# Combine stage rewritten: smaller batches, all expert outputs held on chip, result summed into the residual buffer

A Trainium2 kernel in raw Bass, reviewed for correctness before it was run.

## The reference

~~~python
import numpy as np
import jax
import jax.numpy as jnp
def _softmax(x, axis=-1):
    return jax.nn.softmax(x, axis=axis)
def _gelu(x):
    return jax.nn.gelu(x, approximate=True)
def _silu(x):
    return jax.nn.silu(x)
def _sigmoid(x):
    return jax.nn.sigmoid(x)
def _layernorm(x, axis=-1, eps=1e-05):
    m = jnp.mean(x, axis=axis, keepdims=True)
    v = jnp.var(x, axis=axis, keepdims=True)
    return (x - m) / jnp.sqrt(v + eps)
def _scatter_add(tgt, idx, src, axis=0):
    return tgt.at[idx].add(src)
def _segment_sum(src, seg, n):
    return jax.ops.segment_sum(src, seg, n)
kernel_name = 'mk_adj_ffn_d1_adj_r2_e1c5f3'
def setup_inputs(seed: int=0):
    np.random.seed(seed)
    _w = jnp.asarray
    def _rec_inputs():
        import jax
        import jax.numpy as jnp
        _gk = jax.random.key(seed)
        x = -0.0002928 + 1 * jax.random.normal(jax.random.fold_in(_gk, 1), (4096, 256), jnp.float32)
        _w = (1.0 + jnp.arange(4096, dtype=jnp.float32)) ** (-0.5)
        _w = _w / _w.mean()
        _pij = jnp.clip(0.000976562 * _w[:, None] * _w[None, :], 0.0, 1.0)
        _a = jax.random.uniform(jax.random.fold_in(_gk, 2), (4096, 4096)) < _pij
        _a = jnp.logical_or(_a, jnp.eye(4096, dtype=bool))
        _af = _a.astype(jnp.float32)
        _af = _af * jax.random.uniform(jax.random.fold_in(_gk, 3), (4096, 4096), jnp.float32, 0.05, 1)
        adj = _af
        return (x, adj)
    x, adj = _rec_inputs()
    def _L0_gnn_setup():
        import jax, jax.numpy as jnp
        import numpy as np
        N = 4096
        IN_C = 256
        OUT_C = 256
        key = jax.random.key(seed)
        k1, k2, k3 = jax.random.split(key, 3)
        x = jax.random.normal(k1, (N, IN_C), dtype=jnp.float32)
        adj = jax.random.uniform(k2, (N, N), dtype=jnp.float32)
        w = jax.random.uniform(k3, (IN_C, OUT_C), dtype=jnp.float32)
        return {'x': x, 'adj': adj, 'w': w}
    _L0_gnn_all = _L0_gnn_setup()
    _L0_gnn_in = {k: v for k, v in _L0_gnn_all.items() if k in ('w',)}
    del _L0_gnn_all
    def _L0_ffn_setup():
        import jax, jax.numpy as jnp
        import numpy as np
        B, S, H, E, K = (8, 2048, 256, 8, 2)
        key = jax.random.key(seed)
        ks = jax.random.split(key, 7)
        s_h = 1.0 / np.sqrt(H)
        s_2h = 1.0 / np.sqrt(2 * H)
        return {'x': jax.random.normal(ks[0], (B, S, H), dtype=jnp.float32), 'gate_w': jax.random.uniform(ks[1], (H, E), minval=-s_h, maxval=s_h, dtype=jnp.float32), 'gate_b': jax.random.uniform(ks[2], (E,), minval=-s_h, maxval=s_h, dtype=jnp.float32), 'w1': jax.random.uniform(ks[3], (E, H, 2 * H), minval=-s_h, maxval=s_h, dtype=jnp.float32), 'b1': jax.random.uniform(ks[4], (E, 2 * H), minval=-s_h, maxval=s_h, dtype=jnp.float32), 'w2': jax.random.uniform(ks[5], (E, 2 * H, H), minval=-s_2h, maxval=s_2h, dtype=jnp.float32), 'b2': jax.random.uniform(ks[6], (E, H), minval=-s_2h, maxval=s_2h, dtype=jnp.float32)}
    _L0_ffn_all = _L0_ffn_setup()
    _L0_ffn_in = {k: v for k, v in _L0_ffn_all.items() if k in ('gate_w', 'gate_b', 'w1', 'b1', 'w2', 'b2')}
    del _L0_ffn_all
    return {'x': x, 'adj': adj, 'L0_gnn_w': _L0_gnn_in['w'], 'L0_ffn_gate_w': _L0_ffn_in['gate_w'], 'L0_ffn_gate_b': _L0_ffn_in['gate_b'], 'L0_ffn_w1': _L0_ffn_in['w1'], 'L0_ffn_b1': _L0_ffn_in['b1'], 'L0_ffn_w2': _L0_ffn_in['w2'], 'L0_ffn_b2': _L0_ffn_in['b2']}
def reference(x, adj, L0_gnn_w, L0_ffn_gate_w, L0_ffn_gate_b, L0_ffn_w1, L0_ffn_b1, L0_ffn_w2, L0_ffn_b2):
    import jax
    import jax.numpy as jnp
    def _L0_gnn_ref(x, adj, w):
        import jax, jax.numpy as jnp
        import numpy as np
        N = 4096
        IN_C = 256
        OUT_C = 256
        A = adj + jnp.eye(adj.shape[0], dtype=adj.dtype)
        deg = jnp.sum(A, axis=1)
        d_inv_sqrt = jax.lax.rsqrt(deg)
        A_hat = A * d_inv_sqrt[:, None] * d_inv_sqrt[None, :]
        mm_1 = A_hat @ x
        return jax.nn.elu(mm_1 @ w)
    def _L0_ffn_ref(x, gate_w, gate_b, w1, b1, w2, b2):
        import jax, jax.numpy as jnp
        import numpy as np
        B, S, H, E, K = (8, 2048, 256, 8, 2)
        logits = jnp.einsum('bsh,he->bse', x, gate_w) + gate_b
        topk_vals, topk_idx = jax.lax.top_k(logits, K)
        topk_weights = jax.nn.softmax(topk_vals, axis=-1)
        mask = jax.nn.one_hot(topk_idx, E, dtype=topk_weights.dtype)
        weights = jnp.einsum('bske,bsk->bse', mask, topk_weights)
        h = jax.nn.relu(jnp.einsum('bsh,ehf->bsef', x, w1) + b1)
        expert_out = jnp.einsum('bsef,efh->bseh', h, w2) + b2
        return jnp.einsum('bseh,bse->bsh', expert_out, weights)
    x = x + _L0_gnn_ref(_layernorm(x, axis=-1), adj, L0_gnn_w)
    x = x + _L0_ffn_ref(_layernorm(x, axis=-1)[None], L0_ffn_gate_w, L0_ffn_gate_b, L0_ffn_w1, L0_ffn_b1, L0_ffn_w2, L0_ffn_b2)[0]
    return x
_drawn_inputs = setup_inputs
def setup_inputs(seed=0):
    import zlib
    import numpy as np
    out = dict(_drawn_inputs(seed))
    spreads = {}
    factors = {'L0_ffn_gate_b': 3.717, 'L0_ffn_b1': 8.0, 'L0_ffn_b2': 7.128}
    for name, (base, spread) in spreads.items():
        noise = np.random.default_rng([zlib.crc32(name.encode()), seed]).standard_normal(out[name].shape)
        drawn = base * np.exp(spread * noise) if base else spread * noise
        out[name] = jnp.asarray(drawn.astype(out[name].dtype))
    for name, factor in factors.items():
        out[name] = (out[name] * factor).astype(out[name].dtype)
    return out
~~~

## The kernel before

This version passed the check below.

Parts that the change does not touch are left out, as marked.

~~~python
from contextlib import ExitStack
import concourse.bass as bass
from concourse import mybir
F32 = mybir.dt.float32
F32R = mybir.dt.float32r
BF16 = mybir.dt.bfloat16
I32 = mybir.dt.int32
U32 = mybir.dt.uint32
ALU = mybir.AluOpType
ACT = mybir.ActivationFunctionType
AX = mybir.AxisListType
P = 128
N = 4096
C = 256
KC = C // P
NT = N // P
BW = 512
SUB = BW // P
NB = N // BW
NPAIR = NB // 2
PT = 2 * SUB
RING = 4
EARLY = 6
SUM_LAG = 3
YT = 2
NY = NT // YT
EPS = 1e-5
E = 8
F = 512
KF = F // P
SLOTS = 2 * NT + E - 1
PAD_ROW = 2 * N
FAR = 3.0e38
CW = 2 * NT
WIDTHS = dict(ident=P, before=P, lane=P, tile=SLOTS, expert=E, step=NT, column=CW, row=1)
DEG, BOTH, PROD = "deg", "both", "prod"
# ... lines 37 to 60 left out
def const_slices():
    at, out = 0, {}
    for name, width in WIDTHS.items():
        out[name] = slice(at, at + width)
        at += width
    return out, at
# ... lines 67 to 96 left out
def graph_layer(nc, ctx, x, adj, adj_rows, w, gate_w, gate_b, const, rows, consts, at_const, acc, lg,
# ... lines 98 to 102 left out
    def sb(name, shape, dt=F32):
        return ctx.enter_context(nc.sbuf_tensor(name, shape, dt))
    def ps(name, shape):
        return ctx.enter_context(nc.psum_tensor(name, shape, F32))
    def sem(name):
        return ctx.enter_context(nc.semaphore(name))
# ... lines 109 to 200 left out
    BP = PT // YT
# ... lines 202 to 206 left out
    def n_sums(t):
        return max(b.n_deg + 1 for b in every if b.kind == DEG and b.ip == t)
    block = ctx.enter_context(nc.Block())
    @block.sync
    def _(sp):
        def load_x(t):
            sp.dma_start(acc[:, t * PT:(t + 1) * PT, :], x_pair[t]).then_inc(x_loaded[t], 16)
        def store_rows(pair):
            for q in range(BP):
# ... lines 216 to 254 left out
    def _(pool):
# ... lines 256 to 289 left out
        for b in range(NY - BP):
            pool.wait_ge(xe_loaded[b % 2], 16 * (b // 2 + 1))
            pool.wait_ge(e_ready, b + 1)
            for n in range(b * YT, (b + 1) * YT):
                last = pool.tensor_scalar(acc[:, n, :], acc[:, n, :], 0.0, dinv[:, n:n + 1], ALU.max, ALU.mult)
            last.then_inc(relu_made, 1)
            pool.wait_ge(relu_made, b + 1)
            a = acc[:, b * YT:(b + 1) * YT, :].rearrange(flat)
            pool.tensor_tensor(a, a, xe[b % 2], ALU.add).then_inc(relu_added, 1)
            if b + 2 < NY - BP:
# ... lines 300 to 303 left out
    def _(act):
        def xt_high_part(b):
            act.wait_ge(xt_made, b + 1)
            if b >= 2:
                act.wait_ge(y_made, b - 1)
            act.activation(xtr[:, b % 2, :], ps_x[:, b % 2, :], ACT.Copy).then_inc(xt_high, 1)
        def y_high_part(b):
            act.wait_ge(y_made, b + 1)
            act.activation(zr[:, b * YT:(b + 1) * YT, :].rearrange(flat), ps_y[:, b % 2, :],
                           ACT.Copy).then_inc(y_high, 1)
        def a_high_part(b):
            act.wait_ge(raw_loaded[b.slot], 16 * b.load)
            if b.n_prod >= 2:
                act.wait_ge(block_done, b.n_prod - 1)
            act.activation(ar[:, b.n_prod % 2, :, :], raw[:, b.slot, :, :], ACT.Copy).then_inc(a_high, 1)
        def sum_rows(b):
            if b.halved:
# ... lines 321 to 323 left out
            for k in range(2):
                tile = b.ip * PT + b.s * 2 + k
                half = raw[:, b.slot, 2 * k:2 * k + (1 if b.halved else 2), :]
                last = act.activation(half, half, ACT.Copy, accum_out=sum_a[:, tile, b.jp:b.jp + 1])
            last.then_inc(summed_a, 1)
        def degree_root(t):
            act.wait_ge(deg_inv, t + 1)
            act.activation(rs[:, 1, :], rs[:, 0, :], ACT.Sqrt).then_inc(deg_root, 1)
        def z_high_part(t):
            act.wait_ge(dinv_ready, t + 1)
            for i in range(PT):
                n = t * PT + i
                last = act.activation(zr[:, n, :], z[:, i, :], ACT.Copy, scale=dinv[:, n:n + 1])
                if i % SUB == SUB - 1:
                    last.then_inc(z_high, 1)
        def exps(b):
# ... lines 340 to 343 left out
            for i in range(YT):
                n = b * YT + i
                last = act.activation(e[:, i * C:(i + 1) * C], acc[:, n, :], ACT.Exp, scale=dinv[:, n:n + 1])
            last.then_inc(e_ready, 1)
        def row_root(pair, inv, root):
            act.wait_ge(inv, pair + 1)
            act.activation(rs[:, 1, :], rs[:, 0, :], ACT.Sqrt).then_inc(root, 1)
        def turned_rows(pair, batches):
            for q in batches:
                b = pair * BP + q
                act.wait_ge(xh_turned, b + 1)
                if pair:
                    act.wait_ge(logits_made, b - BP + 1)
                act.activation(xht[q], ps_x[:, q % 2, :], ACT.Copy).then_inc(xht_ready, 1)
        act.wait_ge(w_loaded, 16)
        act.activation(wr[:, :, :], w_raw[:, :, :], ACT.Copy).then_inc(w_high, 1)
        first = list(steps[0][0])
        row_root(0, var_inv, var_root)
# ... lines 362 to 408 left out
    def _(dve):
        chain = Chain(dve, v_step)
        step = chain.step
        def newton(out, a, r, tmp, ready=None):
            step(dve.tensor_tensor(tmp, r, r, ALU.mult))
            step(dve.tensor_tensor(tmp, tmp, a, ALU.mult))
            step(dve.tensor_scalar(tmp, tmp, -0.5, 1.5, ALU.mult, ALU.add))
            last = dve.tensor_tensor(out, r, tmp, ALU.mult)
            if ready:
                last.then_inc(ready, 1)
            else:
                step(last)
        def statistics(t, tiles):
            for i in tiles:
                last = dve.bn_stats(stats[:, i, :], acc[:, t * PT + i, :])
            return last
        def variances(t, inv):
# ... lines 426 to 433 left out
        def normalise(b):
            dve.wait_ge(rstd_ready, b // BP + 1)
            for i in range(b * YT, (b + 1) * YT):
                last = dve.tensor_scalar(acc[:, i, :], acc[:, i, :], mv[:, i, 0:1], rstd[:, i:i + 1],
                                         ALU.subtract, ALU.mult)
            last.then_inc(xn_ready, 1)
        def xt_low_part(b):
# ... lines 441 to 443 left out
        def y_low_part(b):
            dve.wait_ge(y_high, b + 1)
            rows_ = slice(b * YT, (b + 1) * YT)
            dve.tensor_tensor(zl[:, rows_, :].rearrange(flat), ps_y[:, b % 2, :],
                              zr[:, rows_, :].rearrange(flat).bitcast(F32), ALU.subtract).then_inc(y_low, 1)
# ... lines 449 to 467 left out
        def add_strip():
# ... lines 469 to 472 left out
            strips[0] += 1
            out = acc[:, b.i * SUB:(b.i + 1) * SUB, :]
            if b.kind == BOTH and b.jp == 0:
                dve.tensor_copy(out, ps_prod[:, b.strip, :, :]).then_inc(acc_added, 1)
# ... lines 477 to 487 left out
        def z_whole(t):
            pair = slice(t * PT, (t + 1) * PT)
            if t:
                dve.wait_ge(z_added, t)
# ... lines 492 to 502 left out
        def z_low_part(t):
            for half in range(2):
                dve.wait_ge(z_high, 2 * t + half + 1)
                for i in range(half * SUB, (half + 1) * SUB):
                    n = t * PT + i
                    last = dve.scalar_tensor_tensor(zl[:, n, :], z[:, i, :], dinv[:, n:n + 1],
                                                    zr[:, n, :].bitcast(F32), ALU.mult, ALU.subtract)
                last.then_inc(z_low, 1)
        def add_z(t):
            if strips[0]:
                dve.wait_ge(acc_added, strips[0])
            for i in range(PT):
                n = t * PT + i
                if t:
                    last = dve.scalar_tensor_tensor(acc[:, n, :], z[:, i, :], dinv[:, n:n + 1], acc[:, n, :],
                                                    ALU.mult, ALU.add)
                else:
                    last = dve.tensor_scalar(acc[:, n, :], z[:, i, :], dinv[:, n:n + 1], None, ALU.mult)
            last.then_inc(z_added, 1)
            dve.wait_ge(z_added, t + 1)
        def x2(b):
            a = acc[:, b * YT:(b + 1) * YT, :].rearrange(flat)
            e = ee[b % 2]
            if b < NY - BP:
# ... lines 527 to 531 left out
        def relu_x(b):
            a = acc[:, b * YT:(b + 1) * YT, :].rearrange(flat)
            dve.wait_ge(e_ready, b + 1)
            for n in range(b * YT, (b + 1) * YT):
                last = dve.tensor_scalar(acc[:, n, :], acc[:, n, :], 0.0, dinv[:, n:n + 1], ALU.max, ALU.mult)
            step(last)
            dve.tensor_tensor(a, a, x_end[:, b % BP, :], ALU.add).then_inc(relu_end, 1)
        def normalise_rows(pair):
            dve.wait_ge(rstd_ready, NPAIR + pair + 1)
            for q in range(BP):
# ... lines 542 to 545 left out
                for i in range(YT):
                    n = b * YT + i
                    last = dve.tensor_scalar(xh[q][:, i * C:(i + 1) * C], acc[:, n, :], mv[:, n, 0:1],
                                             rstd[:, n:n + 1], ALU.subtract, ALU.mult)
                last.then_inc(xh_ready, 1)
        def variances2(pair):
# ... lines 552 to 637 left out
    def _(pe):
        def transposes(b):
# ... lines 640 to 642 left out
            for i in range(YT):
                for k in range(KC):
                    at_ = (i * KC + k) * P
                    last = pe.transpose(ps_x[:, b % 2, at_:at_ + P], acc[:, b * YT + i, k * P:(k + 1) * P], ident)
            last.then_inc(xt_made, 1)
        def y_tiles(b):
# ... lines 649 to 746 left out
class Weights:
    COUNT = 2 * E
    def __init__(self, nc, ctx, w1, w2):
# ... lines 750 to 752 left out
        self.loaded = [ctx.enter_context(nc.semaphore(f"weights_loaded{n}")) for n in range(self.COUNT)]
        self.high_ready = ctx.enter_context(nc.semaphore("weights_high_ready"))
        self.low_ready = ctx.enter_context(nc.semaphore("weights_low_ready"))
    def tensor(self, name, chunks, width):
        return self.ctx.enter_context(self.nc.sbuf_tensor(name, [P, E, chunks, width], F32R))
# ... lines 758 to 764 left out
    def high_part(self, act, n, buffer):
        act.wait_ge(self.loaded[n], 16)
        act.activation(self.parts(n)[0], buffer, ACT.Copy).then_inc(self.high_ready, 1)
    def low_part(self, pool, n, buffer):
        high, low = self.parts(n)
        pool.wait_ge(self.high_ready, n + 1)
        pool.tensor_tensor(low, buffer, high.bitcast(F32), ALU.subtract).then_inc(self.low_ready, 1)
def route(nc, ctx, weights, b1, consts, at, lg, wts, ids, dst, tile_expert, b1a, b1_loaded):
    def sb(name, shape, dt=F32):
        return ctx.enter_context(nc.sbuf_tensor(name, shape, dt))
    def ps(name, shape):
        return ctx.enter_context(nc.psum_tensor(name, shape, F32))
    def sem(name):
        return ctx.enter_context(nc.semaphore(name))
    STAGES = 4
    stage = [b1a[:, 2 * k:2 * k + 2, :].rearrange("p e f -> p (e f)") for k in range(STAGES)]
    GROUP = 8
# ... lines 782 to 819 left out
    def K(name):
        return consts[:, at[name]]
    block = ctx.enter_context(nc.Block())
    @block.gpsimd
    def _(pool):
# ... lines 825 to 839 left out
    def _(act):
# ... lines 841 to 843 left out
        for g in range(CW // GROUP):
# ... lines 845 to 847 left out
            if g >= 2:
                act.wait_ge(hot_used, g - 1)
            act.activation(hot_q[:, g % 2, :, 1, :], equal[:, g % 2], ACT.Copy, scale=K("row")
                           ).then_inc(row_ready, 1)
        for n in matrices:
            weights.high_part(act, n, stage[n % STAGES])
    @block.vector
    def _(dve):
# ... lines 856 to 865 left out
        def pick(src, top, hot):
            step(dve.tensor_reduce(top, src, AX.X, ALU.max))
            step(dve.tensor_tensor(cand[:, :, :], src, over_e(top), ALU.is_equal))
            step(dve.scalar_tensor_tensor(cand[:, :, :], cand[:, :, :], -float(E), idx, ALU.mult, ALU.add))
            step(dve.tensor_reduce(col[:, 7, :], cand[:, :, :], AX.X, ALU.min))
            step(dve.tensor_tensor(hot, cand[:, :, :], over_e(col[:, 7, :]), ALU.is_equal))
        pick(lg[:, :, :], col[:, 0, :], hot1[:, :, :])
        step(dve.scalar_tensor_tensor(l2[:, :, :], hot1[:, :, :], -FAR, lg[:, :, :], ALU.mult, ALU.add))
        pick(l2[:, :, :], col[:, 1, :], hot2[:, :, :])
        dve.tensor_tensor(col[:, 2, :], col[:, 1, :], col[:, 0, :], ALU.subtract).then_inc(diff_ready, 1)
        dve.tensor_tensor(mask[:, :, :], hot1[:, :, :], hot2[:, :, :], ALU.add).then_inc(mask_ready, 1)
        dve.wait_ge(exp_ready, 1)
        step(dve.tensor_scalar(col[:, 4, :], col[:, 3, :], 1.0, None, ALU.add))
        step(dve.reciprocal(wts[:, 0, :], col[:, 4, :]))
        step(dve.tensor_tensor(wts[:, 1, :], wts[:, 0, :], col[:, 3, :], ALU.mult))
        dve.wait_ge(counts_ready, 1)
        dve.wait_ge(ones2_set, 3)
        step(dve.tensor_copy(tot[:, :, :], ps_tot[:, :, :].rearrange("p t e -> p e t")))
        step(dve.tensor_tensor_scan(incl[:, :, :].rearrange("p e t -> p (e t)"),
                                    keep[:, :, :].rearrange("p e t -> p (e t)"),
                                    tot[:, :, :].rearrange("p e t -> p (e t)"), 0.0, ALU.mult, ALU.add))
        rows_e = incl[:, :, NT - 1:NT].broadcast_to([P, E, NT])
        full = cand[:, :, :].rearrange("p t e -> p (t e)").rearrange("p (e t) -> p e t", e=E)
        step(dve.tensor_tensor(full, rows_e, K("step").unsqueeze(1).broadcast_to([P, E, NT]), ALU.is_gt))
        step(dve.tensor_reduce(ex[:, 0, :], full, AX.X, ALU.add))
        step(dve.tensor_tensor_scan(ex[:, 1, :], ones[:, 0:E], ex[:, 0, :], 0.0, ALU.mult, ALU.add))
        step(dve.tensor_tensor(ex[:, 2, :], ex[:, 1, :], ex[:, 0, :], ALU.subtract))
        step(dve.tensor_scalar(ex[:, 3, :], ex[:, 2, :], float(P), None, ALU.mult))
        step(dve.tensor_tensor(incl[:, :, :], incl[:, :, :], tot[:, :, :], ALU.subtract))
        step(dve.tensor_tensor(incl[:, :, :], incl[:, :, :], ex[:, 3, :].unsqueeze(2).broadcast_to([P, E, NT]),
                               ALU.add))
        step(dve.tensor_tensor(l2[:, :, :], ps_cnt[:, :, :], incl[:, :, :].rearrange("p e t -> p t e"), ALU.add))
        for k, hot in enumerate((hot1, hot2)):
            step(dve.tensor_tensor(cand[:, :, :], hot[:, :, :], l2[:, :, :], ALU.mult))
            step(dve.tensor_reduce(pos[:, k * NT:(k + 1) * NT], cand[:, :, :], AX.X, ALU.add))
        step(dve.tensor_copy(pos_i[:, 0, :], pos[:, :]))
        step(dve.tensor_scalar(pos_i[:, 1, :], pos_i[:, 0, :], P - 1, None, ALU.bitwise_and))
        step(dve.tensor_copy(pos_f[:, 1, :], pos_i[:, 1, :]))
        step(dve.tensor_tensor(pos_f[:, 0, :], pos[:, :], pos_f[:, 1, :], ALU.subtract))
        step(dve.tensor_scalar(pos_f[:, 0, :], pos_f[:, 0, :], 1.0 / P, None, ALU.mult))
        step(dve.tensor_copy(pos_b[:, :, :], pos_f[:, :, :]))
        def hots(g):
            k, columns = g % 2, slice(g * GROUP, (g + 1) * GROUP)
            def spread_over(ap, width):
                return ap[:, columns].unsqueeze(2).broadcast_to([P, GROUP, width])
# ... lines 911 to 917 left out
            dve.wait_ge(equal_ready, g + 1)
            dve.tensor_tensor(hot_q[:, k, :, 0, :], equal[:, k], spread_over(column_b, SLOTS), ALU.mult
                              ).then_inc(hot_ready, 1)
        for g in range(CW // GROUP):
# ... lines 922 to 926 left out
        dve.wait_ge(hot_used, CW // GROUP)
        step(dve.tensor_scalar(v[:, :], ps_ids[:, 0, :], float(P), -float(P), ALU.mult, ALU.add))
        step(dve.tensor_tensor(v[:, :], v[:, :], ps_ids[:, 1, :], ALU.add))
        step(dve.tensor_scalar(pad[:, :], v[:, :], 0.0, None, ALU.is_lt))
        step(dve.tensor_scalar(tf[:, :], K("row").broadcast_to([P, SLOTS]), float(PAD_ROW + P), None, ALU.add))
        step(dve.tensor_tensor(tf[:, :], tf[:, :], pad[:, :], ALU.mult))
        step(dve.tensor_tensor(dst[:, :], tf[:, :], v[:, :], ALU.add))
        step(dve.tensor_scalar(tf[:, :], v[:, :], float(N), -float(N), ALU.is_ge, ALU.mult))
        step(dve.tensor_scalar(v[:, :], v[:, :], 0.0, None, ALU.max))
        step(dve.tensor_tensor(ids[:, :], tf[:, :], v[:, :], ALU.add))
# ... lines 937 to 942 left out
        pe.matmul(ps_tot[:, :, :].rearrange("p t e -> p (t e)"), ones[:, :], flat, start=True,
                  stop=True).then_inc(counts_ready, 1)
        for g in range(CW // GROUP):
            pe.wait_ge(hot_ready, g + 1)
            pe.wait_ge(row_ready, g + 1)
            for c in range(GROUP):
                last = pe.matmul(ps_ids[:, :, :].rearrange("p h q -> p (h q)"), hot_r[:, g % 2, c, :],
                                 hot_q[:, g % 2, c].rearrange("p h q -> p (h q)"), start=(g == 0 and c == 0),
                                 stop=(g == CW // GROUP - 1 and c == GROUP - 1), skip_group_check=True)
            last.then_inc(hot_used, 1)
class TileExperts:
    def __init__(self, eng, table, first, end):
        self.eng, self.table, self.first, self.end, self.known = eng, table, first, end, {}
    def around(self, n, q):
        self.n, self.q = n, q
        return self
    def of(self, step):
        n = self.n + step
        if n not in self.known:
            self.known[n] = self.eng.value_load(self.table[0:1, bass.ds(self.q + step, 1)], min_val=0,
                                                max_val=E - 1)
        return self.known[n]
    def ahead(self):
        if self.first <= self.n + 1 < self.end:
            self.of(1)
def experts(nc, ctx, b1a, b1_loaded, b2, rows, parts, consts, at, ids, dst, tile_expert, weights):
    def sb(name, shape, dt=F32):
        return ctx.enter_context(nc.sbuf_tensor(name, shape, dt))
    def ps(name, shape):
        return ctx.enter_context(nc.psum_tensor(name, shape, F32))
    def sem(name):
        return ctx.enter_context(nc.semaphore(name))
    UNROLL = 8
    RG = 4
    b2a = sb("b2a", [P, E, C])
    xg = sb("xg", [P, RG, C])
    xgr = sb("xgr", [P, C], F32R)
    xgl = sb("xgl", [P, C], F32R)
    h = sb("h", [P, F])
    hr = sb("hr", [P, 2, F], F32R)
    hl = sb("hl", [P, 2, F], F32R)
    yo = sb("yo", [P, 2, C])
    ps_h = ps("ps_h", [P, 2, F])
    ps_xt = ps("ps_xt", [P, 1, BW])
    ps_ht = ps("ps_ht", [P, 2, F])
    ps_o = ps("ps_o", [P, 2, BW])
    xg_loaded = [sem(f"xg_loaded{i}") for i in range(RG)]
    yo_stored = [sem(f"yo_stored{i}") for i in range(2)]
    b2_loaded = sem("b2_loaded")
    xg_turned = sem("xg_turned")
    xg_high = sem("xg_high")
    xg_low = sem("xg_low")
    h_made = sem("h_made")
    h_ready = sem("h_ready")
    h_turned = sem("h_turned")
    h_high = sem("h_high")
    h_low = sem("h_low")
    o_made = sem("o_made")
    o_ready = sem("o_ready")
    block = ctx.enter_context(nc.Block())
    def is_int(q):
        return isinstance(q, int)
    def stages(eng, stage):
        bodies = (SLOTS - 4) // UNROLL
        first = 3 + UNROLL * bodies
        known = TileExperts(eng, tile_expert, 0, 3)
        for q in range(-1, 3):
            stage(q, q % 4, known.around(q, q))
        with eng.Fori(0, bodies) as i:
            known = TileExperts(eng, tile_expert, 0, UNROLL)
            for n in range(UNROLL):
                stage(i * UNROLL + (n + 3), (n + 3) % 4, known.around(n, i * UNROLL + (n + 3)))
        known = TileExperts(eng, tile_expert, first, SLOTS)
        for q in range(first, SLOTS + 1):
            stage(q, q % 4, known.around(q, q))
    @block.sync
    def _(sp):
        sp.wait_ge(xg_loaded[0], 16)
        sp.dma_start(b2a[:, :, :], b2.rearrange("e f -> (e f)").partition_broadcast(P)).then_inc(b2_loaded, 16)
    @block.gpsimd
    def _(pool):
        def gather(q):
            if q >= RG:
                pool.wait_ge(xg_turned, q - RG + 1)
            pool.indirect_dma_start(xg[:, q % RG, :], None, rows,
                                    bass.IndirectOffsetOnAxis(ap=ids[:, q:q + 1].bitcast(U32), axis=0)
                                    ).then_inc(xg_loaded[q % RG], 16)
        def scatter(q):
            pool.wait_ge(o_ready, q + 1)
            if q >= 1:
                pool.wait_ge(yo_stored[1 - q % 2], 16 * ((q + 1) // 2))
            pool.indirect_dma_start(parts,
                                    bass.IndirectOffsetOnAxis(ap=dst[:, q:q + 1].bitcast(U32), axis=0),
                                    yo[:, q % 2, :], None).then_inc(yo_stored[q % 2], 16)
        for q in range(RG):
            gather(q)
        for q in range(SLOTS):
            scatter(q)
            if q + RG < SLOTS:
                gather(q + RG)
        pool.wait_ge(yo_stored[0], 16 * ((SLOTS + 1) // 2))
        pool.wait_ge(yo_stored[1], 16 * (SLOTS // 2))
    @block.scalar
    def _(act):
        def stage(q, k4, known):
            k = k4 % 2
            if not is_int(q) or q + 1 < SLOTS:
                act.wait_ge(xg_turned, q + 2)
                if not is_int(q) or q >= 0:
                    act.wait_ge(h_made, q + 1)
                act.activation(xgr[:, :], ps_xt[:, 0, 0:C], ACT.Copy).then_inc(xg_high, 1)
            if not is_int(q) or 0 <= q < SLOTS:
                act.wait_ge(h_turned, q + 1)
                if not is_int(q) or q >= 2:
                    act.wait_ge(o_made, q - 1)
                act.activation(hr[:, k, :], ps_ht[:, k, :], ACT.Relu).then_inc(h_high, 1)
        stages(act, stage)
    @block.vector
    def _(dve):
        def stage(q, k4, known):
            k = k4 % 2
            if not is_int(q) or 0 <= q < SLOTS:
                e = known.of(0)
                dve.wait_ge(h_made, q + 1)
                if is_int(q) and q == 0:
                    dve.wait_ge(b1_loaded, 16)
                if not is_int(q) or q >= 1:
                    dve.wait_ge(h_turned, q)
                dve.tensor_tensor(h[:, :], ps_h[:, k, :], b1a[:, bass.ds(e, 1), :].rearrange("p e f -> p (e f)"),
                                  ALU.add).then_inc(h_ready, 1)
            if not is_int(q) or q + 1 < SLOTS:
                dve.wait_ge(xg_high, q + 2)
                dve.tensor_tensor(xgl[:, :], ps_xt[:, 0, 0:C], xgr[:, :].bitcast(F32),
                                  ALU.subtract).then_inc(xg_low, 1)
            known.ahead()
            if not is_int(q) or q >= 1:
                e = known.of(-1)
                dve.wait_ge(o_made, q)
                if is_int(q) and q == 1:
                    dve.wait_ge(b2_loaded, 16)
                if not is_int(q) or q >= 3:
                    dve.wait_ge(yo_stored[1 - k], q * 8 - (8 if k else 16))
                dve.tensor_tensor(yo[:, 1 - k, :], ps_o[:, 1 - k, 0:C],
                                  b2a[:, bass.ds(e, 1), :].rearrange("p e f -> p (e f)"),
                                  ALU.add).then_inc(o_ready, 1)
            if not is_int(q) or 0 <= q < SLOTS:
                dve.wait_ge(h_high, q + 1)
                dve.scalar_tensor_tensor(hl[:, k, :], ps_ht[:, k, :], 0.0, hr[:, k, :].bitcast(F32),
                                         ALU.max, ALU.subtract).then_inc(h_low, 1)
        stages(dve, stage)
    @block.tensor
    def _(pe):
        ident = consts[:, at["ident"]]
        def stage(q, k4, known):
            k = k4 % 2
            if not is_int(q) or 0 <= q < SLOTS:
                e = known.of(0)
                pe.wait_ge(xg_low, q + 1)
                if not is_int(q) or q >= 2:
                    pe.wait_ge(h_ready, q - 1)
                for c in range(KC):
                    hi, lo = xgr[:, c * P:(c + 1) * P], xgl[:, c * P:(c + 1) * P]
                    mh, ml = (v[:, bass.ds(e, 1), c, :].rearrange("p e f -> p (e f)") for v in (weights.w1r, weights.w1l))
                    for n, (lhs, rhs) in enumerate(((hi, mh), (hi, ml), (lo, mh))):
                        last = pe.matmul(ps_h[:, k, :], lhs, rhs, start=(c == 0 and n == 0),
                                         stop=(c == KC - 1 and n == 2))
                last.then_inc(h_made, 1)
            known.ahead()
            if not is_int(q) or q + 1 < SLOTS:
                n = q + 1
                g = (k4 + 1) % RG
                pe.wait_ge(xg_loaded[g], n * 4 + (16 - 4 * g))
                if not is_int(q) or q >= 0:
                    pe.wait_ge(xg_low, n)
                for c in range(KC):
                    last = pe.transpose(ps_xt[:, 0, c * P:(c + 1) * P], xg[:, g, c * P:(c + 1) * P], ident)
                last.then_inc(xg_turned, 1)
            if not is_int(q) or q >= 1:
                e = known.of(-1)
                pe.wait_ge(h_low, q)
                if not is_int(q) or q >= 3:
                    pe.wait_ge(o_ready, q - 2)
                for c in range(KF):
                    hi, lo = hr[:, 1 - k, c * P:(c + 1) * P], hl[:, 1 - k, c * P:(c + 1) * P]
                    mh, ml = (v[:, bass.ds(e, 1), c, :].rearrange("p e f -> p (e f)") for v in (weights.w2r, weights.w2l))
                    for n, (lhs, rhs) in enumerate(((hi, mh), (hi, ml), (lo, mh))):
                        last = pe.matmul(ps_o[:, 1 - k, 0:C], lhs, rhs, start=(c == 0 and n == 0),
                                         stop=(c == KF - 1 and n == 2))
                last.then_inc(o_made, 1)
            if not is_int(q) or 0 <= q < SLOTS:
                pe.wait_ge(h_ready, q + 1)
                if not is_int(q) or q >= 2:
                    pe.wait_ge(h_low, q - 1)
                for c in range(KF):
                    last = pe.transpose(ps_ht[:, k, c * P:(c + 1) * P], h[:, c * P:(c + 1) * P], ident)
                last.then_inc(h_turned, 1)
        stages(pe, stage)
def combine(nc, ctx, parts, out, acc, wts):
    def sem(name):
        return ctx.enter_context(nc.semaphore(name))
    CT = 4
    y = ctx.enter_context(nc.sbuf_tensor("y", [P, 2, 2, CT, C], F32))
    o = ctx.enter_context(nc.sbuf_tensor("o", [P, 2, CT, C], F32))
    y_loaded = [sem(f"y_loaded{i}") for i in range(2)]
    o_stored = [sem(f"o_stored{i}") for i in range(2)]
    second = sem("second")
    first_added = sem("first_added")
    out_ready = sem("out_ready")
    parts_v = parts[0:2 * N, :].rearrange("(k b t p) c -> k b p t c", k=2, t=CT, p=P)
    out_v = out.rearrange("(b t p) c -> b p t c", t=CT, p=P)
    NBATCH = NT // CT
    def store(act, b):
        act.wait_ge(out_ready, b + 1)
        act.dma_start(out_v[b], o[:, b % 2, :, :]).then_inc(o_stored[b % 2], 16)
    block = ctx.enter_context(nc.Block())
    @block.sync
    def _(sp):
        for b in range(NBATCH):
            if b >= 2:
                sp.wait_ge(out_ready, b - 1)
            for k in range(2):
                sp.dma_start(y[:, b % 2, k, :, :], parts_v[k, b]).then_inc(y_loaded[b % 2], 16)
    @block.scalar
    def _(act):
        for b in range(NBATCH):
            act.wait_ge(y_loaded[b % 2], 32 * (b // 2 + 1))
            if b >= 2:
                act.wait_ge(o_stored[b % 2], 16 * (b // 2))
            for i in range(CT):
                last = act.activation(o[:, b % 2, i, :], y[:, b % 2, 1, i, :], ACT.Copy, bias=-1.0,
                                      scale=wts[:, 1, b * CT + i:b * CT + i + 1])
            last.then_inc(second, 1)
            if b:
                store(act, b - 1)
        store(act, NBATCH - 1)
        for k in range(2):
            act.wait_ge(o_stored[k], 16 * (NBATCH // 2))
    @block.vector
    def _(dve):
        for b in range(NBATCH):
            dve.wait_ge(y_loaded[b % 2], 32 * (b // 2 + 1))
            for i in range(CT):
                t = b * CT + i
                last = dve.scalar_tensor_tensor(acc[:, t, :], y[:, b % 2, 0, i, :], wts[:, 0, t:t + 1],
                                                acc[:, t, :], ALU.mult, ALU.add)
            last.then_inc(first_added, 1)
            dve.wait_ge(first_added, b + 1)
            dve.wait_ge(second, b + 1)
            ov = o[:, b % 2, :, :]
            dve.tensor_tensor(ov, ov, acc[:, b * CT:(b + 1) * CT, :], ALU.add).then_inc(out_ready, 1)
def graph_then_experts(nc, x, adj, adj_rows, w, gate_w, gate_b, w1, b1, w2, b2, const, out):
    at, width = const_slices()
    rows = nc.dram_tensor("rows", [N, C], F32, kind="Internal").ap()
    parts = nc.dram_tensor("parts", [2 * N + P, C], F32, kind="Internal").ap()
    with ExitStack() as whole:
        def sb(ctx, name, shape, dt=F32):
            return ctx.enter_context(nc.sbuf_tensor(name, shape, dt))
        consts = sb(whole, "consts", [P, width])
        lg = sb(whole, "lg", [P, NT, E])
        wts = sb(whole, "wts", [P, 2, NT])
        ids = sb(whole, "ids", [P, SLOTS], I32)
        dst = sb(whole, "dst", [P, SLOTS], I32)
        tile_expert = sb(whole, "tile_expert", [P, SLOTS], I32)
        acc = sb(whole, "acc", [P, NT, C])
        with ExitStack() as until_combine:
            weights = Weights(nc, until_combine, w1, w2)
            with ExitStack() as ctx:
                graph_layer(nc, ctx, x, adj, adj_rows, w, gate_w, gate_b, const, rows, consts, at, acc, lg,
                            weights)
            weights.w2r = weights.tensor("w2r", KF, C)
            b1a = sb(until_combine, "b1a", [P, E, F])
            b1_loaded = until_combine.enter_context(nc.semaphore("b1_loaded"))
            with ExitStack() as ctx:
                route(nc, ctx, weights, b1, consts, at, lg, wts, ids, dst, tile_expert, b1a, b1_loaded)
            with ExitStack() as ctx:
                experts(nc, ctx, b1a, b1_loaded, b2, rows, parts, consts, at, ids, dst, tile_expert, weights)
        with ExitStack() as ctx:
            combine(nc, ctx, parts, out, acc, wts)
def constants():
    import numpy as np
    lane = np.arange(P)
    table = dict(ident=np.eye(P), before=lane[:, None] < lane[None, :], lane=lane, tile=np.arange(SLOTS),
                 expert=np.arange(E), step=P * np.arange(NT), column=1 + np.arange(CW), row=lane[:, None])
    parts = [np.broadcast_to(table[name], (P, width)) for name, width in WIDTHS.items()]
    return np.ascontiguousarray(np.concatenate(parts, 1).astype(np.float32))
def kernel(**inputs):
    import numpy as np
    import concourse.bacc as bacc
    from concourse.bass_utils import run_bass_kernel_spmd as run
    nc = bacc.Bacc("TRN2", target_bir_lowering=False, num_devices=1)
    a = {name: np.ascontiguousarray(v) for name, v in inputs.items()}
    blocks = a["adj"].T.reshape(NB, SUB, P, NB, BW).transpose(0, 3, 2, 1, 4)
    arrays = {
        "x_in": a["x"], "adj_in": np.ascontiguousarray(blocks), "adj_rows_in": a["adj"],
        "w_in": a["L0_gnn_w"],
        "gate_w_in": a["L0_ffn_gate_w"], "gate_b_in": a["L0_ffn_gate_b"], "w1_in": a["L0_ffn_w1"],
        "b1_in": a["L0_ffn_b1"], "w2_in": a["L0_ffn_w2"], "b2_in": a["L0_ffn_b2"], "const_in": constants(),
    }
    args = [nc.dram_tensor(name, v.shape, mybir.dt.from_np(v.dtype), kind="ExternalInput").ap()
            for name, v in arrays.items()]
    args.append(nc.dram_tensor("out_0", (N, C), F32, kind="ExternalOutput").ap())
    graph_then_experts(nc, *args)
    r = run(nc, [arrays], core_ids=[0])
    return r.results[0]["out_0"]
~~~

## The change

The last stage joins each token's two expert outputs with their routing weights and the residual held in `acc`. The new version gives every tile its own place in a 64 KiB-per-partition `y`, so the SP queue can issue all 32 loads at once without waiting for a buffer to be freed. ScalarE scales the second expert's output in place, VectorE adds both into `acc`, and the store reads `acc` directly, which removes the `o` staging buffer and its back-pressure. Batches shrink from four tiles to two so that compute and stores start sooner.

~~~diff
--- before.py
+++ after.py
@@ -1139,58 +1139,52 @@
         stages(pe, stage)
 def combine(nc, ctx, parts, out, acc, wts):
     def sem(name):
         return ctx.enter_context(nc.semaphore(name))
-    CT = 4
-    y = ctx.enter_context(nc.sbuf_tensor("y", [P, 2, 2, CT, C], F32))
-    o = ctx.enter_context(nc.sbuf_tensor("o", [P, 2, CT, C], F32))
-    y_loaded = [sem(f"y_loaded{i}") for i in range(2)]
-    o_stored = [sem(f"o_stored{i}") for i in range(2)]
+    CT = 2
+    NBATCH = NT // CT
+    y = ctx.enter_context(nc.sbuf_tensor("y", [P, 2, NT, C], F32))
+    y_loaded = [sem(f"y_loaded{b}") for b in range(NBATCH)]
     second = sem("second")
     first_added = sem("first_added")
     out_ready = sem("out_ready")
+    out_stored = sem("out_stored")
     parts_v = parts[0:2 * N, :].rearrange("(k b t p) c -> k b p t c", k=2, t=CT, p=P)
     out_v = out.rearrange("(b t p) c -> b p t c", t=CT, p=P)
-    NBATCH = NT // CT
+    def batch(b):
+        return slice(b * CT, (b + 1) * CT)
     def store(act, b):
         act.wait_ge(out_ready, b + 1)
-        act.dma_start(out_v[b], o[:, b % 2, :, :]).then_inc(o_stored[b % 2], 16)
+        act.dma_start(out_v[b], acc[:, batch(b), :]).then_inc(out_stored, 16)
     block = ctx.enter_context(nc.Block())
     @block.sync
     def _(sp):
         for b in range(NBATCH):
-            if b >= 2:
-                sp.wait_ge(out_ready, b - 1)
             for k in range(2):
-                sp.dma_start(y[:, b % 2, k, :, :], parts_v[k, b]).then_inc(y_loaded[b % 2], 16)
+                sp.dma_start(y[:, k, batch(b), :], parts_v[k, b]).then_inc(y_loaded[b], 16)
     @block.scalar
     def _(act):
         for b in range(NBATCH):
-            act.wait_ge(y_loaded[b % 2], 32 * (b // 2 + 1))
-            if b >= 2:
-                act.wait_ge(o_stored[b % 2], 16 * (b // 2))
-            for i in range(CT):
-                last = act.activation(o[:, b % 2, i, :], y[:, b % 2, 1, i, :], ACT.Copy, bias=-1.0,
-                                      scale=wts[:, 1, b * CT + i:b * CT + i + 1])
+            act.wait_ge(y_loaded[b], 32)
+            for t in range(b * CT, (b + 1) * CT):
+                last = act.activation(y[:, 1, t, :], y[:, 1, t, :], ACT.Copy, bias=-1.0, scale=wts[:, 1, t:t + 1])
             last.then_inc(second, 1)
             if b:
                 store(act, b - 1)
         store(act, NBATCH - 1)
-        for k in range(2):
-            act.wait_ge(o_stored[k], 16 * (NBATCH // 2))
+        act.wait_ge(out_stored, 16 * NBATCH)
     @block.vector
     def _(dve):
         for b in range(NBATCH):
-            dve.wait_ge(y_loaded[b % 2], 32 * (b // 2 + 1))
-            for i in range(CT):
-                t = b * CT + i
-                last = dve.scalar_tensor_tensor(acc[:, t, :], y[:, b % 2, 0, i, :], wts[:, 0, t:t + 1],
-                                                acc[:, t, :], ALU.mult, ALU.add)
+            dve.wait_ge(y_loaded[b], 32)
+            for t in range(b * CT, (b + 1) * CT):
+                last = dve.scalar_tensor_tensor(acc[:, t, :], y[:, 0, t, :], wts[:, 0, t:t + 1], acc[:, t, :],
+                                                ALU.mult, ALU.add)
             last.then_inc(first_added, 1)
             dve.wait_ge(first_added, b + 1)
             dve.wait_ge(second, b + 1)
-            ov = o[:, b % 2, :, :]
-            dve.tensor_tensor(ov, ov, acc[:, b * CT:(b + 1) * CT, :], ALU.add).then_inc(out_ready, 1)
+            dve.tensor_tensor(acc[:, batch(b), :], acc[:, batch(b), :], y[:, 1, batch(b), :],
+                              ALU.add).then_inc(out_ready, 1)
 def graph_then_experts(nc, x, adj, adj_rows, w, gate_w, gate_b, w1, b1, w2, b2, const, out):
     at, width = const_slices()
     rows = nc.dram_tensor("rows", [N, C], F32, kind="Internal").ap()
     parts = nc.dram_tensor("parts", [2 * N + P, C], F32, kind="Internal").ap()
~~~

## The check

The check is the build for the chip, then a run in the instruction-level simulator with its race detector on. The run must end, and the outputs must be finite and agree with the reference within bounds. The ways it can end:

A. it passes
B. a data race: two accesses to the same memory (SBUF, PSUM or DRAM) that nothing orders, a PSUM bank conflict among them
C. a semaphore race: a wait that different increments can meet, or an increment or clear that is not ordered with a wait and can change what the wait sees
D. deadlock or hang: instructions wait on each other for ever, whether the build finds the cycle, the simulator stops, or the run times out
E. NaN or inf turns up in an output or on the way
F. wrong values: finite, but they differ from the reference by more than the check allows
G. a read of memory that was never written or still holds another tile's data, or an access out of bounds
H. the build refuses the kernel: no space, an operand or instruction that the hardware rules do not allow, or a check of the builder such as low-precision accumulation
I. the chip stops the program with an error

## The review, before the run

Only `combine` changes, so the questions are its buffers, its semaphores, and what its larger `y` now covers.

**SBUF space and reuse.** `y` is `[P, 2, NT, C]` in F32, which is 2·32·256·4 = 64 KiB per partition. The outer stack holds `acc` (32 KiB), `consts` (560 floats) and a few small tables, about 37 KiB in all. The total is near 101 KiB of about 208 KiB, so it fits.

The old `y` and `o` took 24 KiB of the space freed by `until_combine`. The new `y` reaches further into it, over more of the weights and possibly the buffers after them.

- The PE reads the weights, and its last matmuls precede the last `o_made`.
- The loads of `b1a` and `b2a` are waited on by VectorE, and every gather into `xg` by the PE.
- The scatters out of `yo` are drained by Pool's two final `yo_stored` waits.

What orders SP's first load after all this is the end of the experts' `Block`. The old code already relied on that: its first loads had no wait, read `parts` and overwrote the freed area. This is the least visible ordering, but its kind is unchanged.

**`y`, first half.** SP writes `y[:, k, batch(b), :]` once per `(k, b)` and never again, so dropping `sp.wait_ge(out_ready, b - 1)` is sound. VectorE reads `y[:, 0, t, :]` after `dve.wait_ge(y_loaded[b], 32)`.

**`y`, second half.** ScalarE rewrites `y[:, 1, t, :]` in place, element for element, after its own wait for 32. VectorE reads it only after `dve.wait_ge(second, b + 1)`. ScalarE's later batches touch other tiles.

**`acc`.** The multiply-add writes two tiles. `dve.wait_ge(first_added, b + 1)` orders the following `tensor_tensor` after them. That add writes the same bytes it reads, with identical access patterns. `out_ready` rides on it, and `store` waits for `out_ready` at `b + 1` before the DMA reads `acc[:, batch(b), :]`. VectorE may be working on batch b+1 during that DMA, but in a disjoint 2 KiB run per partition. No engine writes batch b again.

**Semaphore counts.**
- `y_loaded[b]`: two loads of 16 make 32, and both waits ask for exactly 32. There is one semaphore per batch, so a later load cannot fill an earlier count.
- `second`, `first_added` and `out_ready`: 16 increments each, waited for at b+1.
- `out_stored`: 16 stores of 16 make 256, and the only wait is for `16 * NBATCH` = 256. Sharing the semaphore among stores in flight is harmless because no partial value is waited for. Other waits in this kernel already reach 576.
- `combine` now takes 20 semaphores instead of 7. The weights and experts stages free more than that.

**Deadlock.** ScalarE at batch b raises `second` before it blocks in `store(act, b - 1)`. That store needs VectorE's add for b-1, which needs `second` at b, already raised one trip earlier. SP waits for nothing, and the final store follows the loop. There is no cycle.

**Shapes and layout.** `parts_v` with k=2, t=2, p=128 gives b = 8192/512 = 16, equal to `NBATCH`. Row `k·N + (b·2+t)·128 + p` lands in `y[p, k, b·2+t]`. `out_v` maps `acc` tile `b·2+t` to the same token rows. Tile order is the same as with `CT = 4`. The add's operands are all `[128, 2, 256]`.

**DMA rules.** Partitions come from dim 0 and the last dim is contiguous. Each load has 256 runs of 1 KiB, about 17 descriptors per engine, far below the 65,535 limit in the Trainium skill's page "DMA: Bandwidth & Descriptors".

**Uninitialised reads.** All `y` bytes are loaded before use. The coverage of `parts` is untouched.

**Numerics.** The result is still `(y1·w1 − 1) + (y0·w0 + acc)` in fp32. Only the operands of the final add are swapped. The −1 is applied once per element.

The place that deserves the least trust is the wider reuse of freed SBUF by loads that carry no wait. The barrier that the old version needed covers it.

A 94%, B 2%, C 1%, D 0.5%, E 0.5%, F 0.5%, G 0.5%, H 0.7%, I 0.3%

Forecast: A

## The result

The version passed the check.

## Which parts matter

Each of these was run through the same check:

- the change without its part at lines 1161 to 1164 (from `if b >= 2:`) of the kernel before: was refused by the build ("IndexError: too many indices for AP: access pattern is 4-dimensional, but 5 were indexed /   line 1240, in kernel: graph_then_experts(nc, *args) /   line 1216, in graph_then_experts: combine(nc, ctx, parts, out, acc, wts)")

## Why

The pass means the simulator found no race, no hang, no read of unwritten memory and no value out of bounds. The reasons below are read from the code. The one run with a part left out settles little.

**One slot per tile in `y`.** The old loads reused two slots, so SP waited with `sp.wait_ge(out_ready, b - 1)`. The new `y` is `[P, 2, NT, C]`, and each pair `(k, b)` writes `y[:, k, batch(b), :]` once. No later load overwrites a slot, so no back-pressure is needed.

The run that kept the old load loop was refused by the build, with "too many indices for AP: access pattern is 4-dimensional, but 5 were indexed". This shows that the load must change together with the shape of `y`. It says nothing about whether the wait could go.

**One load semaphore per batch.** All 32 loads may be in flight together. `y_loaded[b]` receives two increments of 16, and both readers wait for 32, so the wait is met only when both loads of that batch have landed.

The slip here would have been to drop SP's wait but keep `y_loaded[b % 2]`. Loads of batches 0 and 2 would then share a counter, and partial counts from batch 2 could meet batch 0's wait for 32 (not run).

**In-place work on the second half.** ScalarE rewrites `y[:, 1, t, :]` after its own wait on `y_loaded[b]`. VectorE reads those tiles only after `dve.wait_ge(second, b + 1)`. Without that wait the add would race with ScalarE and could take unscaled rows (not run).

**`acc` as store source.** Batch b's multiply-adds write `acc`, and the add that follows reads the same tiles. `dve.wait_ge(first_added, b + 1)` orders the two; the same engine alone does not. The store waits with `act.wait_ge(out_ready, b + 1)`, and `out_ready` rides on that add. A store that waited for `first_added` would have raced with the add (not run). While the store reads batch b, VectorE works on other tiles, and nothing writes batch b again.

**One store semaphore.** `out_stored` collects 16 stores of 16, which is 256. Its only wait is `16 * NBATCH`, the full total. A partial wait on this shared counter would not say which store had finished. None exists, because the `o` buffer that needed one is gone.

**No cycle.** In code order ScalarE raises `second` for batch b before it enters `store(act, b - 1)`. VectorE's add for b-1 needs `second` at b, which ScalarE raised on the trip before. SP waits for nothing.

**Layout.** With `t=CT` in both rearranges and `CT = 2`, tile `b * CT + t` keeps the same token rows in `parts_v`, `acc` and `out_v`. A different `t` in one view would have left the two sides of a DMA with different numbers of tiles (not run).

**Space.** `y` takes 64 KiB per partition beside about 36 KiB of lasting buffers, and the build accepted it.

What the code shown does not settle is the boundary before `combine`. SP's first loads overwrite SBUF freed by the earlier stage and read `parts` with no wait of their own. Pool's final `yo_stored` waits drain the scatters, but no line shown ties them to SP. The end of the experts' `Block` must do so, and its code is not shown. The old version, whose first loads had no wait either, passed with the same reliance.

## On a chip

The pass leaves open whether the unwaited first loads in `combine` stay behind the last scatters and the last uses of the freed SBUF on a chip; the code shows only Pool's waits and the end of the `Block`, and no chip run is shown. The Trainium skill's page "DMA: Bandwidth & Descriptors" says that a DMA reading what an earlier DMA wrote needs that DMA's completion semaphore waited on before it is issued, so the block end has to carry that order to SP.

## The review in hindsight

The forecast was right. The deciding step was to ask what replaces the removed `sp.wait_ge(out_ready, b - 1)`, and to answer with two facts from the code: each `(k, b)` slot is written once, and there is "one semaphore per batch, so a later load cannot fill an earlier count". Counting `out_stored` to 256 and finding no partial wait on it closed the other semaphore risk.

The weaker part is the freed space. The review rested the order on the end of the experts' `Block` and supported it by the old version's pass, since no line shown states what that end does. It called this the least visible ordering and gave this place the least trust, which was fair. It also left open how far `y` reaches: the four weight tensors are 32 KiB each by the `[P, E, chunks, width]` shape, 128 KiB in all, so a 64 KiB `y` fits inside the space they free. Where the allocator puts it is not shown.

## What to carry to other kernels

When a change removes a back-pressure wait, check two things together: that no later load writes a buffer slot a second time, and that no two DMAs now in flight feed a semaphore on which a partial count is waited for. On a semaphore shared by several DMAs in flight together, check that each wait asks for their full total, since a smaller count does not tell which of them have landed. When results are accumulated in place and stored from the same buffer, the store must wait for the last writer, and a VectorE read of bytes that the VectorE instruction before it wrote still needs a wait or an explicit drain between the two.
